# A change to a kernel

A Trainium2 kernel in Tile for eight cores. Each change is traced through the code before it is run; then its result is given, and at the end why.

## The inputs

From the reference program:

~~~python
kernel_name = 'mk_vit_tower_d1_tok_img768_r4_17e925'
~~~

The reference program's inputs, by name, type and shape, before any split over the cores:

~~~text
x: bfloat16 [64, 224, 224, 3]
L0_tok_W: bfloat16 [3840, 192]
L0_tok_b: bfloat16 [192]
L0_attn_w_attn: bfloat16 [192, 576]
L0_attn_b_attn: bfloat16 [576]
L0_attn_w_proj: bfloat16 [192, 192]
L0_attn_b_proj: bfloat16 [192]
L0_attn_rel_emb: bfloat16 [511, 16]
L0_ffn_Wqk: bfloat16 [192, 384]
L0_ffn_bqk: bfloat16 [384]
L0_ffn_Wv: bfloat16 [3, 192, 64]
L0_ffn_bv: bfloat16 [3, 64]
L0_ffn_conv_w: bfloat16 [64, 1, 3]
L0_ffn_conv_b: bfloat16 [64]
L0_ffn_glob: bfloat16 [4, 64]
L0_ffn_pos_bias: bfloat16 [64, 64]
L0_ffn_Wg1: bfloat16 [192, 32]
L0_ffn_bg1: bfloat16 [32]
L0_ffn_Wg2: bfloat16 [32, 3]
L0_ffn_bg2: bfloat16 [3]
L0_ffn_Wp: bfloat16 [192, 192]
L0_ffn_bp: bfloat16 [192]
~~~

## The kernel

This version passes the check below. Parts that the changes do not touch are left out, as marked.

~~~python
from concourse import mybir
BF = mybir.dt.bfloat16
F32 = mybir.dt.float32
FR = mybir.dt.float32r
AF = mybir.ActivationFunctionType
OP = mybir.AluOpType
AX = mybir.AxisListType
def input_shard_spec():
    return {"x": (("core_a", "core_b", "hbm"), None, None, None)}
def kernel(tc, ins, outs):
    nc = tc.nc
    V, S, G, PE = nc.vector, nc.scalar, nc.gpsimd, nc.tensor
    x, out = ins["x"], outs[0]
    NP = 4
    with (
        tc.sbuf_pool(name="cst", bufs=1) as cst,
        tc.sbuf_pool(name="big", bufs=1) as big,
        tc.sbuf_pool(name="wk", bufs=2) as wk,
        tc.sbuf_pool(name="st2", bufs=1) as st2,
        tc.psum_pool(name="psS", bufs=1) as psS,
        tc.psum_pool(name="psY", bufs=1) as psY,
        tc.psum_pool(name="psF", bufs=2) as psF,
        tc.psum_pool(name="psP", bufs=1) as psP,
    ):
        cur = [None]
        turn = [0]
        def mmt(shape=(128, 512), dt=F32):
            turn[0] += 1
            pool = cur[0] or (psF, psF, psP)[turn[0] % 3]
            return pool.tile(list(shape), dt, name="mm", tag="mm")
        st_cm = tc.sbuf_pool(name="st", bufs=1)
        st = st_cm.__enter__()
        Wt = st.tile([128, 2, 5, 576], BF, name="Wt")
        xs = [[st.tile([112, 8, 336], BF, name=f"xs{h}{q}") for q in range(2)] for h in range(2)]
# ... lines 35 to 42 left out
        def load192(name, src, cols, eng):
            r1 = cst.tile([128, cols], BF, name=name + "_r1")
            r2 = cst.tile([128, cols], BF, name=name + "_r2")
            eng.dma_start(out=r1[:], in_=src[0:128, :])
            eng.dma_start(out=r2[0:64, :], in_=src[128:192, :])
            eng.dma_start(out=r2[64:128, :], in_=src[128:192, :])
            return r1, r2
        rows = cst.tile([16, 192], BF, name="rows")
        G.memset(rows[:], 0.0)
        rel = cst.tile([98, 2, 16], BF, name="rel")
        G.memset(rel[:], 0.0)
        ident = cst.tile([128, 128], BF, name="ident")
        G.memset(ident[:], 1.0)
        G.affine_select(out=ident[:], in_=ident[:], pattern=[[1, 128]], compare_op=OP.is_equal, fill=0.0, base=0, channel_multiplier=-1)
# ... lines 57 to 69 left out
        wv1 = cst.tile([128, 3, 64], BF, name="wv_r1")
        wv2 = cst.tile([128, 3, 64], BF, name="wv_r2")
# ... lines 72 to 77 left out
        def loadb(name, src, n):
            t = cst.tile([98, n], BF, name=name)
            nc.sync.dma_start(out=t[:], in_=src.broadcast_to([98, n]))
            return t
# ... lines 82 to 86 left out
        msk = cst.tile([128, 4], F32, name="msk")
        for i, (d, e) in enumerate(((16, 0), (16, 1), (8, 0), (8, 1))):
            V.tensor_reduce(out=msk[:, i:i + 1], in_=ident[:].rearrange("p (a e d) -> p a e d", e=2, d=d)[:, :, e, :], axis=AX.XY, op=OP.add)
        ones = cst.tile([128, 128], BF, name="ones")
        V.memset(ones[:], 1.0)
        onesA = cst.tile([128, 128], BF, name="onesA")
        V.memset(onesA[:], 0.0)
        V.memset(onesA[0:64, :], 1.0)
        onesAB = cst.tile([128, 2], BF, name="onesAB")
# ... lines 96 to 98 left out
        nhalf = cst.tile([98, 4], F32, name="nhalf")
        V.memset(nhalf[:], -0.5)
        zer = cst.tile([128, 192], BF, name="zer")
        V.memset(zer[:], 0.0)
        I1 = cst.tile([128, 192], FR, name="I1")
        I2A = cst.tile([128, 192], FR, name="I2A")
        I2B = cst.tile([128, 192], FR, name="I2B")
# ... lines 106 to 108 left out
        V.tensor_copy(I2A[0:64, 128:192], ident[0:64, 0:64])
        V.tensor_copy(I2B[64:128, 128:192], ident[64:128, 64:128])
        xT = st2.tile([128, 6, 8, 14, 14], BF, name="xT")
        xr = [st.tile([112, 14, 384], BF, name=f"xr{h}") for h in range(2)]
        n = 0
        for h in range(2):
            for q in range(2):
                rv = xr[h][:, 7 * q:7 * q + 7].rearrange("p g (i e) -> p g i e", i=8)
# ... lines 117 to 124 left out
                for c in range(3):
                    tp = mmt((128, 7, 112), BF)
                    for g in range(7):
                        PE.transpose(tp[:, g, :], xr[h][:, 7 * q + g].rearrange("p (u c) -> p c u", c=3)[:, c], ident[0:112, 0:112])
                    dst = xT[:, h * 3 + c, :, 7 * q:7 * q + 7, :]
                    src = tp[:].rearrange("p g (b i) -> p b g i", b=8)
                    if n % 2 == 0:
                        V.tensor_copy(dst, src)
# ... lines 133 to 135 left out
        wM = [[st2.tile([128, 576], BF, name=f"wM{h}{i}") for i in range(2)] for h in range(2)]
        wL = [st.tile([128, 2, 576], BF, name=f"wL{h}") for h in range(2)]
        wR = [st.tile([128, 2, 576], BF, name=f"wR{h}") for h in range(2)]
        for h in range(2):
            w = [Wt[:, h, s] for s in range(5)]
            s12 = st.tile([128, 576], F32, name=f"s12_{h}")
            s34 = st.tile([128, 576], F32, name=f"s34_{h}")
            V.tensor_add(s12[:], w[1], w[2])
            G.tensor_add(s34[:], w[3], w[4])
            V.tensor_add(s12[:], s12[:], w[0])
            V.tensor_add(s12[:], s12[:], s34[:])
# ... lines 147 to 150 left out
        pb = mmt()
# ... lines 152 to 154 left out
        bc = cst.tile([128, 32], F32, name="bc")
        V.tensor_copy(bc[:], pb[:, 0:32])
        def bcol(i, t):
            return bc[:, 16 * t + i:16 * t + i + 1]
        bqm = cst.tile([128, 2, 2], F32, name="bqm")
        for t in range(2):
            for e in range(2):
                V.tensor_mul(bqm[:, t, e:e + 1], bcol(0, t), msk[:, e:e + 1])
        def lost_sets():
            for h in range(2):
                er = 0 if h == 0 else 13
                rest = slice(1, 14) if h == 0 else slice(0, 13)
                allr = slice(0, 14)
                lost = (2, 4) if h == 0 else (1, 3)
                sets = [(h, Wt[:, h, s], allr) for s in lost]
                for i, s in enumerate((3, 4)):
                    sets.append((2, wL[h][:, i], rest if s in lost else allr))
                for i, s in enumerate((1, 2)):
                    sets.append((3, wR[h][:, i], rest if s in lost else allr))
                for c in range(3):
                    for i, (sd, w_, rr) in enumerate(sets):
                        xk = xT[:, 3 * h + c]
                        z = xk[:, :, rr, er] if sd < 2 else xk[:, :, 0 if sd == 2 else 13, rr]
                        yield sd, w_[:, 192 * c:192 * c + 192], rr, z, h == 0 and c == 0 and i == 0, h == 1 and c == 2 and i == 5
        Cs1 = cst.tile([128, 4, 8, 14], F32, name="Cs1")
        Cs2 = cst.tile([128, 4, 4, 14], F32, name="Cs2")
# ... lines 181 to 193 left out
        hT = [big.tile([128, 588], FR, name=f"h_{p}") for p in range(NP)]
        def embed(p):
            h_ = hT[p]
            mats = [(k, i, wM[k // 3][i][:, 192 * (k % 3):192 * (k % 3) + 192]) for k in range(6) for i in range(2)]
            I_ = mmt()
            for n_, (k, i, w_) in enumerate(mats):
                PE.matmul(I_[:, 0:392], lhsT=w_[:, 0:128], rhs=xT[:, k, 2 * p:2 * p + 2], start=n_ == 0, stop=n_ == 11)
            V.tensor_scalar(out=h_[:, 0:392].rearrange("p (b i j) -> p b i j", b=2, i=14), in0=I_[:, 0:392].rearrange("p (b j i) -> p b i j", b=2, i=14), scalar1=bcol(6, 0), scalar2=None, op0=OP.add)
            yield
            J_ = mmt()
            for n_, (k, i, w_) in enumerate(mats):
                for ab in range(2):
                    PE.matmul(J_[64 * ab:64 * ab + 64, 0:196], lhsT=w_[:, 128:192], rhs=xT[:, k, 2 * p + ab], start=n_ == 0, stop=n_ == 11)
            S.activation(out=h_[:, 392:588].rearrange("p (i j) -> p i j", i=14), in_=J_[:, 0:196].rearrange("p (j i) -> p i j", i=14), func=AF.Identity, bias=bcol(6, 1))
            if p == 0:
                yield
            hv1 = h_[:, 0:392].rearrange("p (b i j) -> p b i j", b=2, i=14)
            hv2 = h_[:, 392:588].rearrange("p (i j) -> p i j", i=14)
            for s in range(4):
                for hv, cs in ((hv1, Cs1[:, s, 2 * p:2 * p + 2]), (hv2, Cs2[:, s, p])):
                    a = hv[..., 13 * s, :] if s < 2 else hv[..., 13 * (s - 2)]
                    (V if p == 0 and hv is hv1 else G).tensor_sub(a, a, cs)
            yield
# ... lines 217 to 221 left out
        def make(name, r1, r2, cols, center):
            k1 = cst.tile([128, cols], BF, name=name + "_k1") if center else r1
            kA = cst.tile([128, cols], BF, name=name + "_kA")
            kB = cst.tile([128, cols], BF, name=name + "_kB")
            G.memset(kA[64:128, :], 0.0)
            G.memset(kB[0:64, :], 0.0)
            if not center:
                G.tensor_copy(kA[0:64, :], r2[0:64])
                G.tensor_copy(kB[64:128, :], r2[64:128])
                return k1, kA, kB
            for c0 in range(0, cols, 288):
                c1 = min(cols, c0 + 288)
                w = c1 - c0
                pm = mmt()
                PE.matmul(pm[:, 0:w], lhsT=ones[:], rhs=r1[:, c0:c1], start=True, stop=False)
                PE.matmul(pm[:, 0:w], lhsT=onesA[:], rhs=r2[:, c0:c1], start=False, stop=True)
                V.scalar_tensor_tensor(out=k1[:, c0:c1], in0=pm[:, 0:w], scalar=-1.0 / 192, in1=r1[:, c0:c1], op0=OP.mult, op1=OP.add)
                V.scalar_tensor_tensor(out=kA[0:64, c0:c1], in0=pm[0:64, 0:w], scalar=-1.0 / 192, in1=r2[0:64, c0:c1], op0=OP.mult, op1=OP.add)
                V.scalar_tensor_tensor(out=kB[64:128, c0:c1], in0=pm[64:128, 0:w], scalar=-1.0 / 192, in1=r2[64:128, c0:c1], op0=OP.mult, op1=OP.add)
            return k1, kA, kB
        def second(name, W, c0):
            k1, kA, kB = W
            t = cst.tile([128, 3, 128], BF, name=name + "_P")
            cs = slice(c0 + 128, c0 + 192)
            G.memset(t[:], 0.0)
            G.tensor_copy(t[:, 0, 0:64], k1[:, cs])
            G.tensor_copy(t[:, 1, 64:128], k1[:, cs])
            G.tensor_copy(t[0:64, 2, 0:64], kA[0:64, cs])
            G.tensor_copy(t[64:128, 2, 64:128], kB[64:128, cs])
            return t
        Watt = make("watt", watt1[:], watt2[:], 576, True)
        Pq, Pk = second("aq", Watt, 0), second("ak", Watt, 192)
        rel8 = cst.tile([98, 2, 8, 16], BF, name="rel8")
# ... lines 255 to 259 left out
        relT = cst.tile([128, 2, 196], F32, name="relT")
        for t in range(2):
            V.tensor_scalar(out=relT[:, t], in0=pr[:, 0:196], scalar1=bcol(1, t), scalar2=None, op0=OP.add)
        vaug = [cst.tile([98, 2, 12, 17], BF, name=f"vaug{i}") for i in range(4)]
        vaf = [cst.tile([98, 2, 3, 65], BF, name=f"vaf{i}") for i in range(4)]
# ... lines 265 to 268 left out
        ra = cst.tile([98, 8, 24], F32, name="ra")
        rf = cst.tile([98, 8, 6], F32, name="rf")
        def lin(W, P, c0, r1, r2, p1, p2, mid=None):
            k1, kA, kB = W
            PE.matmul(p1, lhsT=k1[:, c0:c0 + 128], rhs=r1, start=True, stop=False)
            if mid is not None:
                mid()
            PE.matmul(p1[:, 0], lhsT=kA[:, c0:c0 + 128], rhs=r2, start=False, stop=False)
            PE.matmul(p1[:, 1], lhsT=kB[:, c0:c0 + 128], rhs=r2, start=False, stop=True)
            PE.matmul(p2, lhsT=P[:, 0], rhs=r1[:, 0], start=True, stop=False)
            PE.matmul(p2, lhsT=P[:, 1], rhs=r1[:, 1], start=False, stop=False)
            PE.matmul(p2, lhsT=P[:, 2], rhs=r2, start=False, stop=True)
        def v1v(t):
            return t[:, 0:392].rearrange("p (b t) -> p b t", b=2)
        def square(h, name):
            sqc[0] += 1
            sq = sql[sqc[0] % len(sql)]
            S.activation(out=sq[:, 0:588], in_=h[:], func=AF.Square)
            return sq
        sql = [cst.tile([128, 618], BF, name=f"sq{i}") for i in range(3)]
        sqc = [0]
        hbl = [cst.tile([128, 618], BF, name=f"hb{i}") for i in range(2)]
        for t in sql + hbl:
            G.memset(t[:, 588:618], 0.0)
        def token_sums(o, src, w, wAB, n):
            for f in range(2):
                for b in range(2):
                    PE.matmul(o[:, 2 * f + b], lhsT=src[:, 196 * b + 98 * f:196 * b + 98 * f + n], rhs=w, start=True, stop=False)
                    PE.matmul(o[:, 2 * f + b], lhsT=src[:, 392 + 98 * f:392 + 98 * f + n], rhs=wAB[:, b], start=False, stop=True)
        def rstd_of(s1, s2):
            m = wk.tile([98, 4], F32, name="lm")
            e = wk.tile([98, 4], F32, name="le")
            r = wk.tile([98, 4], F32, name="lr")
            rb = wk.tile([98, 4, 64], BF, name="lrb")
            V.tensor_scalar(out=m[:], in0=s1, scalar1=1.0 / 192, scalar2=None, op0=OP.mult)
            V.tensor_scalar(out=e[:], in0=s2, scalar1=1.0 / 192, scalar2=1e-5, op0=OP.mult, op1=OP.add)
            V.tensor_mul(m[:], m[:], m[:])
            V.tensor_sub(e[:], e[:], m[:])
            G.tensor_tensor(out=r[:], in0=e[:], in1=nhalf[:], op=OP.pow)
            V.tensor_copy(rb[:], r[:].rearrange("p (t o) -> p t o", o=1).broadcast_to([98, 4, 64]))
            return r, rb
        def normalise(h, rb, name):
            p1, p2 = mmt(), mmt()
            for f in range(2):
                for b in range(2):
                    PE.matmul(p1[:, 196 * b + 98 * f:196 * b + 98 * f + 98], lhsT=rb[:, 2 * f + b, 0:1].broadcast_to([98, 128]), rhs=ident[0:98, 0:98], start=True, stop=True)
                PE.matmul(p2[:, 98 * f:98 * f + 98], lhsT=rb[:, 2 * f:2 * f + 2].rearrange("p a b -> p (a b)"), rhs=ident[0:98, 0:98], start=True, stop=True)
            n = wk.tile([128, 588], BF, name=name)
            V.tensor_mul(n[:, 0:392], h[:, 0:392], p1[:, 0:392])
            V.tensor_mul(n[:, 392:588], h[:, 392:588], p2[:, 0:196])
            return n[:, 0:392].rearrange("p (b t) -> p b t", b=2), n[:, 392:588]
        ptl = [[cst.tile([98, 2, 324], BF, name=f"pt{i}_{k}") for i in range(n)] for k, n in enumerate((5, 3))]
        ptc = [0, 0]
        for t in ptl[0] + ptl[1]:
            G.memset(t[:, :, 294:324], 0.0)
        def scores(units, scale, kind=0):
            s = psS.tile([98, 4, 512], F32, name="s")
            for r, (k, q) in enumerate(units):
                PE.matmul(s[:, r, 0:196], lhsT=k[:, 0:98], rhs=q, start=True, stop=True)
            for r, (k, q) in enumerate(units):
                PE.matmul(s[:, r, 196:294], lhsT=k[:, 98:196], rhs=q[:, 98:196], start=True, stop=True)
            pts = []
            for r in range(0, len(units), 2):
                ptc[kind] += 1
                pt = ptl[kind][ptc[kind] % len(ptl[kind])]
                S.activation(out=pt[:, :, 0:294], in_=s[:, r:r + 2, 0:294], func=AF.Exp, scale=scale)
                d = pt[:, :, 0:294].rearrange("p r (z t) -> p r z t", z=3)[:, :, 0:3:2]
                G.affine_select(out=d, in_=d, pattern=[[0, 2], [0, 2], [1, 98]], compare_op=OP.is_ge, fill=0.0, base=0, channel_multiplier=-1)
                pts += [pt[:, 0], pt[:, 1]]
            return pts
        def pv(yd, i, pt, va):
            PE.matmul(yd[:, 0, i], lhsT=pt[:, 0:128], rhs=va[:, 0, i], start=True, stop=True)
            PE.matmul(yd[:, 1, i], lhsT=pt[:, 98:226], rhs=va[:, 0, i], start=True, stop=False)
            PE.matmul(yd[:, 1, i], lhsT=pt[:, 196:324], rhs=va[:, 1, i], start=False, stop=True)
        def to_features(tk, name):
            tp = mmt((128, 588), BF)
            for i in range(3):
                for f in range(2):
                    PE.transpose(tp[:, 196 * i + 98 * f:196 * i + 98 * f + 98], tk[:, f, 128 * i:128 * i + 128], ident[0:98, 0:98])
            y = wk.tile([128, 588], BF, name=name)
            S.copy(y[:], tp[:])
            return y[:, 0:392].rearrange("p (b t) -> p b t", b=2), y[:, 392:588]
        def scale_tokens(tk, b, ydh, rr, d):
            nh = 192 // d
            yv = ydh.rearrange("p (f h) d -> p f h d", f=2)
            rv = rr.rearrange("p (f h o) -> p f h o", f=2, o=1)
            for h0, h1, o in ((0, 128 // d, 128 * b), (128 // d, nh, 256 + 64 * b)):
                V.tensor_mul(
                    tk[:, :, o:o + (h1 - h0) * d].rearrange("p f (h d) -> p f h d", d=d),
                    yv[:, :, h0:h1, 0:d],
                    rv[:, :, h0:h1].broadcast_to([98, 2, h1 - h0, d]),
                )
        st_a = {}
        def pre(p):
            h = hT[p]
            sq = square(h, "sq")
            ps = mmt()
            s1 = ps[:, 0:4].rearrange("p (t o) -> p t o", o=1)
            s2 = ps[:, 8:12].rearrange("p (t o) -> p t o", o=1)
            hb = hbl[p % 2]
            G.tensor_copy(hb[:, 0:588], h[:])
            token_sums(s1, hb, ones[:, 0:1], onesAB[:].rearrange("p (a o) -> p a o", o=1), 128)
            token_sums(s2, sq, ones[:, 0:1], onesAB[:].rearrange("p (a o) -> p a o", o=1), 128)
            r, rb = rstd_of(s1[0:98, :, 0], s2[0:98, :, 0])
            yield
            n1, n2 = normalise(h, rb, "n")
            yield
            pq1, pq2 = mmt(), mmt()
            lin(Watt, Pq, 0, n1, n2, v1v(pq1), pq2[:, 0:196])
            Q = []
            for e in range(2):
                a = wk.tile([128, 2, 196], BF, name=f"qa{e}")
                b = wk.tile([128, 196], BF, name=f"qb{e}")
                V.tensor_scalar(out=a[:].rearrange("p b t -> p (b t)"), in0=pq1[:, 0:392], scalar1=bcol(0, 0), scalar2=msk[:, e:e + 1], op0=OP.add, op1=OP.mult)
                S.activation(out=b[:], in_=pq2[:, 0:196], func=AF.Identity, bias=bqm[:, 1, e:e + 1], scale=msk[:, e:e + 1])
                Q.append((a, b))
            yield
            pk1, pk2 = mmt(), mmt()
            lin(Watt, Pk, 192, n1, n2, v1v(pk1), pk2[:, 0:196])
            k1 = wk.tile([128, 2, 196], BF, name="k1")
            k2 = wk.tile([128, 196], BF, name="k2")
            V.tensor_add(k1[:], v1v(pk1), relT[:, 0:1].broadcast_to([128, 2, 196]))
            V.tensor_add(k2[:], pk2[:, 0:196], relT[:, 1])
            yield
            for b in range(2):
                pvv = mmt()
                for hf in range(2):
                    o = pvv[0:98, 192 * hf:192 * hf + 192]
                    ts = slice(98 * hf, 98 * hf + 98)
                    PE.matmul(o, lhsT=n1[:, b, ts], rhs=Watt[0][:, 384:576], start=True, stop=False)
                    PE.matmul(o, lhsT=n2[:, ts], rhs=Watt[1 + b][:, 384:576], start=False, stop=True)
                va = vaug[2 * (p % 2) + b]
                S.copy(va[:].rearrange("p f h d -> p (f h) d")[:, :, 0:16], pvv[0:98, 0:384].rearrange("p (g d) -> p g d", d=16))
                yield
            st_a[p] = (Q, k1, k2)
        st_g = {}
        def attention1(p):
            h = hT[p]
            Q, k1, k2 = st_a[p]
            tk = wk.tile([98, 2, 384], BF, name="yt")
            for b in range(2):
                va = vaug[2 * (p % 2) + b]
                ydt = psY.tile([128, 512], F32, name="ydt")
                yd = ydt[:, 0:408].rearrange("p (f h d) -> p f h d", f=2, h=12)
                jobs = [[(e, j, 2 * j + e, True) for j in range(4)] for e in range(2)]
                jobs.append([(e, 2 * b + i, 8 + 2 * i + e, False) for e in range(2) for i in range(2)])
                for job in jobs:
                    units = []
                    for e, j, hd, t1 in job:
                        rs = slice(32 * j, 32 * j + 32)
                        units.append((k1[rs, b], Q[e][0][rs, b]) if t1 else (k2[rs], Q[e][1][rs]))
                    for (e, j, hd, t1), pt in zip(job, scores(units, 0.25)):
                        pv(yd, hd, pt, va)
                    yield
                rr = ra[:, 2 * p + b]
                ydh = ydt[0:98, 0:408].rearrange("p (g d) -> p g d", d=17)
                V.reciprocal(rr, ydh[:, :, 16])
                scale_tokens(tk, b, ydh, rr, 16)
                yield
            st_y[p] = tk
        st_y = {}
        def project(p):
            h = hT[p]
            y1, y2 = to_features(st_y[p], "yT")
            pr1, pr2 = mmt(), mmt()
            lin(Wpr, Ppr, 0, y1, y2, v1v(pr1), pr2[:, 0:196])
            g = wk.tile([128, 588], FR, name="g")
            V.scalar_tensor_tensor(out=g[:, 0:392], in0=pr1[:, 0:392], scalar=bpj[:, 0:1], in1=h[:, 0:392], op0=OP.add, op1=OP.add)
            V.scalar_tensor_tensor(out=g[:, 392:588], in0=pr2[:, 0:196], scalar=bpj[:, 1:2], in1=h[:, 392:588], op0=OP.add, op1=OP.add)
            st_g[p] = g
            yield
        def gate(a):
            V.tensor_add(a[:], a[:], bg1v)
            pz = wk.tile([98, 4, 3, 32], F32, name="gp")
            for t in range(4):
                V.scalar_tensor_tensor(out=pz[:, t], in0=a[:, t:t + 1, :].broadcast_to([98, 3, 32]), scalar=0.0, in1=wg2v[:, t], op0=OP.max, op1=OP.mult)
            L = wk.tile([98, 4, 3], F32, name="L")
            V.tensor_reduce(out=L[:].rearrange("p t e -> p (t e)"), in_=pz[:].rearrange("p t e j -> p (t e) j"), axis=AX.X, op=OP.add)
            V.tensor_add(L[:], L[:], bg2v)
            m = wk.tile([98, 4], F32, name="gm")
            mb = lambda z: z[:].rearrange("p (t o) -> p t o", o=1).broadcast_to([98, 4, 3])
            def softmax(dst, src, keep=None):
                V.tensor_reduce(out=m[:], in_=src[:], axis=AX.X, op=OP.max)
                V.tensor_sub(dst[:], src[:], mb(m))
                S.activation(out=dst[:], in_=dst[:], func=AF.Exp)
                if keep is not None:
                    V.tensor_mul(dst[:], dst[:], keep[:])
                V.tensor_reduce(out=m[:], in_=dst[:], axis=AX.X, op=OP.add)
                V.reciprocal(m[:], m[:])
                V.tensor_mul(dst[:], dst[:], mb(m))
            g = wk.tile([98, 4, 3], F32, name="gg")
            softmax(g, L)
            c = wk.tile([98, 4, 3], F32, name="gc")
            V.tensor_tensor(out=c[:, :, 0:2], in0=g[:, :, 1:3], in1=g[:, :, 0:1].broadcast_to([98, 4, 2]), op=OP.is_le)
            V.tensor_tensor(out=c[:, :, 2:3], in0=g[:, :, 2:3], in1=g[:, :, 1:2], op=OP.is_le)
            nn = wk.tile([98, 4, 3], F32, name="gn")
            V.tensor_scalar(out=nn[:], in0=c[:], scalar1=-1.0, scalar2=1.0, op0=OP.mult, op1=OP.add)
            kp = wk.tile([98, 4, 3], F32, name="gk")
# ... lines 467 to 469 left out
            w = wk.tile([98, 4, 3], F32, name="gw")
            softmax(w, g, kp)
            return w
        def ffn(p, cc):
# ... lines 474 to 482 left out
            ga = wk.tile([98, 4, 32], F32, name="ga")
# ... lines 484 to 486 left out
            yield
            pq1, pq2 = mmt(), mmt()
            v = v1v(pq1)
            def taps():
                for i, (k1_, kA, kB) in enumerate(Wtap):
                    so, si = (slice(1, 196), slice(0, 195)) if i == 0 else (slice(0, 195), slice(1, 196))
                    PE.matmul(v[:, :, so], lhsT=k1_[:], rhs=n1[:, :, si], start=False, stop=False, skip_group_check=True)
                    PE.matmul(v[:, 0, so], lhsT=kA[:], rhs=n2[:, si], start=False, stop=False, skip_group_check=True)
                    PE.matmul(v[:, 1, so], lhsT=kB[:], rhs=n2[:, si], start=False, stop=False, skip_group_check=True)
            lin(Wqk, Pfq, 0, n1, n2, v, pq2[:, 0:196], mid=taps)
            q1 = wk.tile([128, 2, 196], BF, name="fq1")
            q2 = wk.tile([128, 196], BF, name="fq2")
            V.tensor_scalar(out=q1[:].rearrange("p b t -> p (b t)"), in0=pq1[:, 0:392], scalar1=bq2[:, 0:1], scalar2=None, op0=OP.add)
            V.tensor_scalar(out=q1[0:64, :, 0], in0=q1[0:64, :, 0], scalar1=edge[:, 0:1], scalar2=None, op0=OP.subtract)
            V.tensor_scalar(out=q1[0:64, :, 195], in0=q1[0:64, :, 195], scalar1=edge[:, 1:2], scalar2=None, op0=OP.subtract)
            S.activation(out=q2[:], in_=pq2[:, 0:196], func=AF.Identity, bias=bq2[:, 1:2])
            yield
            pk1, pk2 = mmt(), mmt()
            lin(Wqk, Pfk, 192, n1, n2, v1v(pk1), pk2[:, 0:196])
            k1 = wk.tile([128, 2, 196], BF, name="fk1")
            k2 = wk.tile([128, 196], BF, name="fk2")
            V.tensor_scalar(out=k1[:].rearrange("p b t -> p (b t)"), in0=pk1[:, 0:392], scalar1=bcol(5, 0), scalar2=None, op0=OP.add)
            S.activation(out=k2[:], in_=pk2[:, 0:196], func=AF.Identity, bias=bcol(5, 1))
# ... lines 510 to 526 left out
            tk = wk.tile([98, 2, 384], BF, name="ct")
            pt1 = scores([(k1[64 * r:64 * r + 64, b], q1[64 * r:64 * r + 64, b]) for b in range(2) for r in range(2)], 0.125, 1)
            pt2 = scores([(k2[64 * r:64 * r + 64], q2[64 * r:64 * r + 64]) for r in range(2)], 0.125, 1)
            yield
            for b in range(2):
                ydt = mmt()
                yd = ydt[:, 0:390].rearrange("p (f e d) -> p f e d", f=2, e=3)
                for e in range(2):
                    pv(yd, e, pt1[2 * b + e], vv[b])
                pv(yd, 2, pt2[b], vv[b])
# ... lines 537 to 540 left out
                wr = wk.tile([98, 6], F32, name=f"wr{b}")
# ... lines 542 to 546 left out
            ob = big.tile([98, 2, 384], BF, name=f"ob{p}")
# ... lines 548 to 562 left out
            yield
        def weave(*gens):
            live = [[g, n, 0, pool] for g, n, pool in gens]
            while live:
                e = min(live, key=lambda e: (e[2] + 0.5) / e[1])
                cur[0] = e[3]
                try:
                    next(e[0])
                    e[2] += 1
                except StopIteration:
                    live.remove(e)
                cur[0] = None
        def drain(g):
            for _ in g:
                pass
# ... lines 578 to 580 left out
        bvb = cst.tile([128, 2], BF, name="bvb")
# ... lines 582 to 590 left out
        bpj = cst.tile([128, 2], F32, name="bpj")
# ... lines 592 to 594 left out
        def ffn_weights():
            nonlocal Wqk, Wv, Wp, Wg, WgAB, Pfq, Pfk, Wtap, edge, bq2
            Wqk = make("wqk", wqk1[:], wqk2[:], 384, True)
            Pfq, Pfk = second("fq", Wqk, 0), second("fk", Wqk, 192)
            yield
            pm = mmt()
            PE.matmul(pm[:, 0:32], lhsT=ones[:], rhs=wg1[:], start=True, stop=False)
            PE.matmul(pm[:, 0:32], lhsT=onesA[:], rhs=wg2_[:], start=False, stop=True)
            Wg = cst.tile([128, 34], FR, name="Wg")
            WgAB = cst.tile([128, 2, 34], FR, name="WgAB")
            V.tensor_copy(Wg[:, 32:34], ones[:, 0:2])
            V.tensor_copy(WgAB[:].rearrange("p a b -> p (a b)"), zer[:, 0:68])
            V.tensor_copy(WgAB[0:64, 0, 32:34], ones[0:64, 0:2])
            V.tensor_copy(WgAB[64:128, 1, 32:34], ones[64:128, 0:2])
            V.scalar_tensor_tensor(out=Wg[:, 0:32], in0=pm[:, 0:32], scalar=-1.0 / 192, in1=wg1[:], op0=OP.mult, op1=OP.add)
            V.scalar_tensor_tensor(out=WgAB[0:64, 0, 0:32], in0=pm[0:64, 0:32], scalar=-1.0 / 192, in1=wg2_[0:64], op0=OP.mult, op1=OP.add)
            V.scalar_tensor_tensor(out=WgAB[64:128, 1, 0:32], in0=pm[64:128, 0:32], scalar=-1.0 / 192, in1=wg2_[64:128], op0=OP.mult, op1=OP.add)
            yield
            cw = cst.tile([128, 3, 64], F32, name="cw")
            pcw = mmt()
            cwr = cst.tile([16, 3, 128], BF, name="cwr")
            for j in range(3):
                V.tensor_copy(cwr[:, j, :], ident[0:16, 10 + j:11 + j].broadcast_to([16, 128]))
                PE.matmul(pcw[:, 64 * j:64 * j + 64], lhsT=cwr[:, j, :], rhs=rows[:, 0:64], start=True, stop=True)
            V.tensor_copy(cw[:].rearrange("p a b -> p (a b)"), pcw[:, 0:192])
            yield
            Wtap = []
            for j in (0, 2):
                ks = []
                for i, k in enumerate(Wqk):
                    t = cst.tile([128, 128], BF, name=f"tap{j}_{i}")
                    G.memset(t[:, 64:128], 0.0)
                    G.tensor_mul(t[:, 0:64], k[:, 0:64], cw[:, j, :])
                    ks.append(t)
                Wtap.append(ks)
            for k in Wqk:
                G.tensor_mul(k[:, 0:64], k[:, 0:64], cw[:, 1, :])
            yield
            edge = cst.tile([64, 2], F32, name="edge")
            V.tensor_mul(edge[:, 0:1], bc[0:64, 4:5], bc[0:64, 10:11])
            V.tensor_mul(edge[:, 1:2], bc[0:64, 4:5], bc[0:64, 12:13])
            bq2 = cst.tile([128, 2], F32, name="bq2")
            V.tensor_copy(bq2[:, 0:1], bcol(4, 0))
            V.tensor_copy(bq2[:, 1:2], bcol(4, 1))
            V.tensor_mul(bq2[0:64, 0:1], bq2[0:64, 0:1], bc[0:64, 11:12])
            V.tensor_add(bq2[0:64, 0:1], bq2[0:64, 0:1], edge[:, 0:1])
            V.tensor_add(bq2[0:64, 0:1], bq2[0:64, 0:1], edge[:, 1:2])
            V.tensor_add(bq2[0:64, 0:1], bq2[0:64, 0:1], bc[0:64, 8:9])
            Wv = make("wv", wv1[:].rearrange("p e d -> p (e d)"), wv2[:].rearrange("p e d -> p (e d)"), 192, True)
            yield
            Wp = make("wp", wp1[:], wp2[:], 192, False)
            yield
        Wqk = Wv = Wp = Wg = WgAB = Pfq = Pfk = Wtap = edge = bq2 = None
        bg2v = bg2r[:].rearrange("p (o e) -> p o e", o=1).broadcast_to([98, 4, 3])
        bg1v = bg1r[:].rearrange("p (o e) -> p o e", o=1).broadcast_to([98, 4, 32])
        wg2v = wg2r[:].rearrange("p (o j e) -> p o e j", o=1, e=3).broadcast_to([98, 4, 3, 32])
        bvf = bvr[:].rearrange("p (e d) -> p e d", e=3)
        bpf = bpr[:].rearrange("p (o e) -> p o e", o=1).broadcast_to([98, 2, 192])
        st_cm.__exit__(None, None, None)
        rc_cm = tc.sbuf_pool(name="rc", bufs=1, reuse_waits="tile")
        rc = rc_cm.__enter__()
        recv = [rc.tile([98, 8, 768], BF, name=f"recv{i}") for i in range(NP)]
        o_ = out.rearrange("(r j b) (p h) d -> j b p r (h d)", r=8, j=NP, h=2)
        with tc.collective(replica_groups=[list(range(8))], shared_outs=[r[:] for r in recv], sems=NP) as cc:
            weave((attention1(0), 8, psF), (ffn_weights(), 6, psF), (pre(1), 6, psP), (embed(2), 2, psP))
            weave((attention1(1), 8, psF), (ffn(0, cc), 17, psF), (pre(2), 6, psP), (embed(3), 2, psP))
            weave((attention1(2), 8, psF), (ffn(1, cc), 17, psF), (pre(3), 6, psP))
            weave((attention1(3), 8, psF), (ffn(2, cc), 17, psF))
# ... lines 663 to 665 left out
~~~

## The check

Each version is built for the chip and then run in the instruction-level simulator with its race detector on. The run must end, and the outputs must be finite and agree with the reference within bounds. A version can fail by a data race, a semaphore race, a deadlock, NaN or inf, wrong values, a read of memory that it has not written, or a refusal by the build. The simulator fills memory that was never written with NaN and refuses most reads of bytes that still belong to an earlier tile. Tile gives a tile its slot at its first write; tiles of one tag take their slots in the order in which the code first writes them, while other ready work may be reordered; a deadlock over slots is found when the kernel is built.

## Change 1, to the kernel above

~~~diff
--- before.py
+++ after.py
@@ -17,16 +17,16 @@
         tc.sbuf_pool(name="big", bufs=1) as big,
         tc.sbuf_pool(name="wk", bufs=2) as wk,
         tc.sbuf_pool(name="st2", bufs=1) as st2,
-        tc.psum_pool(name="psS", bufs=1) as psS,
+        tc.psum_pool(name="psS", bufs=3) as psS,
         tc.psum_pool(name="psY", bufs=1) as psY,
         tc.psum_pool(name="psF", bufs=2) as psF,
-        tc.psum_pool(name="psP", bufs=1) as psP,
+        tc.psum_pool(name="psP", bufs=2) as psP,
     ):
         cur = [None]
         turn = [0]
         def mmt(shape=(128, 512), dt=F32):
             turn[0] += 1
-            pool = cur[0] or (psF, psF, psP)[turn[0] % 3]
+            pool = cur[0] or (psF, psP)[turn[0] % 2]
             return pool.tile(list(shape), dt, name="mm", tag="mm")
         st_cm = tc.sbuf_pool(name="st", bufs=1)
         st = st_cm.__enter__()
@@ -85,7 +85,9 @@
         bvr = loadb("bvr", ins["L0_ffn_bv"].rearrange("(o e) d -> o (e d)", o=1), 192)
         bpr = loadb("bpr", ins["L0_ffn_bp"].rearrange("(r c) -> r c", r=1), 192)
         msk = cst.tile([128, 4], F32, name="msk")
-        for i, (d, e) in enumerate(((16, 0), (16, 1), (8, 0), (8, 1))):
+        mskh = cst.tile([128, 8], F32, name="mskh")
+        V.tensor_reduce(out=mskh[:], in_=ident[:].rearrange("p (h d) -> p h d", d=16), axis=AX.X, op=OP.add)
+        for i, d, e in ((2, 8, 0), (3, 8, 1)):
             V.tensor_reduce(out=msk[:, i:i + 1], in_=ident[:].rearrange("p (a e d) -> p a e d", e=2, d=d)[:, :, e, :], axis=AX.XY, op=OP.add)
         ones = cst.tile([128, 128], BF, name="ones")
         V.memset(ones[:], 1.0)
@@ -109,11 +111,11 @@
         V.tensor_copy(I2A[0:64, 128:192], ident[0:64, 0:64])
         V.tensor_copy(I2B[64:128, 128:192], ident[64:128, 64:128])
         xT = st2.tile([128, 6, 8, 14, 14], BF, name="xT")
-        xr = [st.tile([112, 14, 384], BF, name=f"xr{h}") for h in range(2)]
         n = 0
         for h in range(2):
             for q in range(2):
-                rv = xr[h][:, 7 * q:7 * q + 7].rearrange("p g (i e) -> p g i e", i=8)
+                xr = st.tile([112, 7, 384], BF, name="xr", bufs=2)
+                rv = xr[:].rearrange("p g (i e) -> p g i e", i=8)
                 sv = xs[h][q][:].rearrange("p i (g e) -> p g i e", g=7)
                 if q == 0:
                     V.tensor_copy(rv, sv)
@@ -125,7 +127,7 @@
                 for c in range(3):
                     tp = mmt((128, 7, 112), BF)
                     for g in range(7):
-                        PE.transpose(tp[:, g, :], xr[h][:, 7 * q + g].rearrange("p (u c) -> p c u", c=3)[:, c], ident[0:112, 0:112])
+                        PE.transpose(tp[:, g, :], xr[:, g].rearrange("p (u c) -> p c u", c=3)[:, c], ident[0:112, 0:112])
                     dst = xT[:, h * 3 + c, :, 7 * q:7 * q + 7, :]
                     src = tp[:].rearrange("p g (b i) -> p b g i", b=8)
                     if n % 2 == 0:
@@ -138,8 +140,8 @@
         wR = [st.tile([128, 2, 576], BF, name=f"wR{h}") for h in range(2)]
         for h in range(2):
             w = [Wt[:, h, s] for s in range(5)]
-            s12 = st.tile([128, 576], F32, name=f"s12_{h}")
-            s34 = st.tile([128, 576], F32, name=f"s34_{h}")
+            s12 = st.tile([128, 576], F32, name="s12", bufs=1)
+            s34 = st.tile([128, 576], F32, name="s34", bufs=1)
             V.tensor_add(s12[:], w[1], w[2])
             G.tensor_add(s34[:], w[3], w[4])
             V.tensor_add(s12[:], s12[:], w[0])
@@ -156,10 +158,6 @@
         V.tensor_copy(bc[:], pb[:, 0:32])
         def bcol(i, t):
             return bc[:, 16 * t + i:16 * t + i + 1]
-        bqm = cst.tile([128, 2, 2], F32, name="bqm")
-        for t in range(2):
-            for e in range(2):
-                V.tensor_mul(bqm[:, t, e:e + 1], bcol(0, t), msk[:, e:e + 1])
         def lost_sets():
             for h in range(2):
                 er = 0 if h == 0 else 13
@@ -268,11 +266,9 @@
             G.memset(t[:, :, :, 64], 1.0)
         ra = cst.tile([98, 8, 24], F32, name="ra")
         rf = cst.tile([98, 8, 6], F32, name="rf")
-        def lin(W, P, c0, r1, r2, p1, p2, mid=None):
+        def lin(W, P, c0, r1, r2, p1, p2):
             k1, kA, kB = W
             PE.matmul(p1, lhsT=k1[:, c0:c0 + 128], rhs=r1, start=True, stop=False)
-            if mid is not None:
-                mid()
             PE.matmul(p1[:, 0], lhsT=kA[:, c0:c0 + 128], rhs=r2, start=False, stop=False)
             PE.matmul(p1[:, 1], lhsT=kB[:, c0:c0 + 128], rhs=r2, start=False, stop=True)
             PE.matmul(p2, lhsT=P[:, 0], rhs=r1[:, 0], start=True, stop=False)
@@ -317,29 +313,37 @@
             V.tensor_mul(n[:, 0:392], h[:, 0:392], p1[:, 0:392])
             V.tensor_mul(n[:, 392:588], h[:, 392:588], p2[:, 0:196])
             return n[:, 0:392].rearrange("p (b t) -> p b t", b=2), n[:, 392:588]
-        ptl = [[cst.tile([98, 2, 324], BF, name=f"pt{i}_{k}") for i in range(n)] for k, n in enumerate((5, 3))]
+        ptl = [[cst.tile([98, 422], BF, name=f"pt{i}_{k}") for i in range(n)] for k, n in enumerate((7, 5))]
         ptc = [0, 0]
+        kal = [cst.tile([128, 618], BF, name=f"ka{i}") for i in range(2)]
+        fkl = [cst.tile([128, 618], BF, name=f"fk{i}") for i in range(2)]
         for t in ptl[0] + ptl[1]:
-            G.memset(t[:, :, 294:324], 0.0)
-        def scores(units, scale, kind=0):
-            s = psS.tile([98, 4, 512], F32, name="s")
-            for r, (k, q) in enumerate(units):
-                PE.matmul(s[:, r, 0:196], lhsT=k[:, 0:98], rhs=q, start=True, stop=True)
-            for r, (k, q) in enumerate(units):
-                PE.matmul(s[:, r, 196:294], lhsT=k[:, 98:196], rhs=q[:, 98:196], start=True, stop=True)
-            pts = []
-            for r in range(0, len(units), 2):
-                ptc[kind] += 1
-                pt = ptl[kind][ptc[kind] % len(ptl[kind])]
-                S.activation(out=pt[:, :, 0:294], in_=s[:, r:r + 2, 0:294], func=AF.Exp, scale=scale)
-                d = pt[:, :, 0:294].rearrange("p r (z t) -> p r z t", z=3)[:, :, 0:3:2]
-                G.affine_select(out=d, in_=d, pattern=[[0, 2], [0, 2], [1, 98]], compare_op=OP.is_ge, fill=0.0, base=0, channel_multiplier=-1)
-                pts += [pt[:, 0], pt[:, 1]]
-            return pts
-        def pv(yd, i, pt, va):
-            PE.matmul(yd[:, 0, i], lhsT=pt[:, 0:128], rhs=va[:, 0, i], start=True, stop=True)
-            PE.matmul(yd[:, 1, i], lhsT=pt[:, 98:226], rhs=va[:, 0, i], start=True, stop=False)
-            PE.matmul(yd[:, 1, i], lhsT=pt[:, 196:324], rhs=va[:, 1, i], start=False, stop=True)
+            G.memset(t[:, 196:422], 0.0)
+        for t in kal + fkl:
+            G.memset(t[:, 588:618], 0.0)
+        qfl = [cst.tile([128, 6, 196], BF, name=f"qf{i}") for i in range(2)]
+        for t in qfl:
+            G.memset(t[0:64, 2:4], 0.0)
+            G.memset(t[0:64, 5], 0.0)
+            G.memset(t[64:128, 0:2], 0.0)
+            G.memset(t[64:128, 4], 0.0)
+        def probs(mms, diag, n, scale, kind=0):
+            s = psS.tile([128, 512], F32, name="s")
+            for c0, k, q in mms:
+                w = 1
+                for z in q.shape[1:]:
+                    w *= z
+                PE.matmul(s[:, c0:c0 + w], lhsT=k, rhs=q, start=True, stop=True)
+            ptc[kind] += 1
+            pt = ptl[kind][ptc[kind] % len(ptl[kind])]
+            S.activation(out=pt[:, 0:n], in_=s[0:98, 0:n], func=AF.Exp, scale=scale)
+            d = pt[:, 0:n].rearrange("p (z t) -> p z t", t=98)[:, 0::diag]
+            G.affine_select(out=d, in_=d, pattern=[[0, n // 98 // diag], [1, 98]], compare_op=OP.is_ge, fill=0.0, base=0, channel_multiplier=-1)
+            return pt
+        def pv(yd, i, pa, ca, pb, cb, va):
+            PE.matmul(yd[:, 0, i], lhsT=pa[:, ca:ca + 128], rhs=va[:, 0, i], start=True, stop=True)
+            PE.matmul(yd[:, 1, i], lhsT=pa[:, ca + 98:ca + 226], rhs=va[:, 0, i], start=True, stop=False)
+            PE.matmul(yd[:, 1, i], lhsT=pb[:, cb:cb + 128], rhs=va[:, 1, i], start=False, stop=True)
         def to_features(tk, name):
             tp = mmt((128, 588), BF)
             for i in range(3):
@@ -375,20 +379,21 @@
             yield
             pq1, pq2 = mmt(), mmt()
             lin(Watt, Pq, 0, n1, n2, v1v(pq1), pq2[:, 0:196])
-            Q = []
-            for e in range(2):
-                a = wk.tile([128, 2, 196], BF, name=f"qa{e}")
-                b = wk.tile([128, 196], BF, name=f"qb{e}")
-                V.tensor_scalar(out=a[:].rearrange("p b t -> p (b t)"), in0=pq1[:, 0:392], scalar1=bcol(0, 0), scalar2=msk[:, e:e + 1], op0=OP.add, op1=OP.mult)
-                S.activation(out=b[:], in_=pq2[:, 0:196], func=AF.Identity, bias=bqm[:, 1, e:e + 1], scale=msk[:, e:e + 1])
-                Q.append((a, b))
+            qs = wk.tile([128, 588], BF, name="qs")
+            V.tensor_scalar(out=qs[:, 0:392], in0=pq1[:, 0:392], scalar1=bcol(0, 0), scalar2=None, op0=OP.add)
+            S.activation(out=qs[:, 392:588], in_=pq2[:, 0:196], func=AF.Identity, bias=bcol(0, 1))
+            Q1 = wk.tile([128, 8, 2, 196], BF, name="Q1")
+            Q2 = wk.tile([128, 8, 196], BF, name="Q2")
+            for i in range(8):
+                V.tensor_scalar(out=Q1[:, i].rearrange("p b t -> p (b t)"), in0=qs[:, 0:392], scalar1=mskh[:, i:i + 1], scalar2=None, op0=OP.mult)
+            for i in range(8):
+                V.tensor_scalar(out=Q2[:, i], in0=qs[:, 392:588], scalar1=mskh[:, i:i + 1], scalar2=None, op0=OP.mult)
             yield
             pk1, pk2 = mmt(), mmt()
             lin(Watt, Pk, 192, n1, n2, v1v(pk1), pk2[:, 0:196])
-            k1 = wk.tile([128, 2, 196], BF, name="k1")
-            k2 = wk.tile([128, 196], BF, name="k2")
-            V.tensor_add(k1[:], v1v(pk1), relT[:, 0:1].broadcast_to([128, 2, 196]))
-            V.tensor_add(k2[:], pk2[:, 0:196], relT[:, 1])
+            k = kal[p % 2]
+            V.tensor_add(k[:, 0:392].rearrange("p (b t) -> p b t", b=2), v1v(pk1), relT[:, 0:1].broadcast_to([128, 2, 196]))
+            V.tensor_add(k[:, 392:588], pk2[:, 0:196], relT[:, 1])
             yield
             for b in range(2):
                 pvv = mmt()
@@ -400,25 +405,23 @@
                 va = vaug[2 * (p % 2) + b]
                 S.copy(va[:].rearrange("p f h d -> p (f h) d")[:, :, 0:16], pvv[0:98, 0:384].rearrange("p (g d) -> p g d", d=16))
                 yield
-            st_a[p] = (Q, k1, k2)
+            st_a[p] = (Q1, Q2, k)
         st_g = {}
         def attention1(p):
             h = hT[p]
-            Q, k1, k2 = st_a[p]
+            Q1, Q2, k = st_a[p]
             tk = wk.tile([98, 2, 384], BF, name="yt")
             for b in range(2):
                 va = vaug[2 * (p % 2) + b]
                 ydt = psY.tile([128, 512], F32, name="ydt")
                 yd = ydt[:, 0:408].rearrange("p (f h d) -> p f h d", f=2, h=12)
-                jobs = [[(e, j, 2 * j + e, True) for j in range(4)] for e in range(2)]
-                jobs.append([(e, 2 * b + i, 8 + 2 * i + e, False) for e in range(2) for i in range(2)])
-                for job in jobs:
-                    units = []
-                    for e, j, hd, t1 in job:
-                        rs = slice(32 * j, 32 * j + 32)
-                        units.append((k1[rs, b], Q[e][0][rs, b]) if t1 else (k2[rs], Q[e][1][rs]))
-                    for (e, j, hd, t1), pt in zip(job, scores(units, 0.25)):
-                        pv(yd, hd, pt, va)
+                for g in range(3):
+                    Q = Q1[:, 4 * g:4 * g + 4, b] if g < 2 else Q2[:, 4 * b:4 * b + 4]
+                    o = 196 * b if g < 2 else 392
+                    pa = [probs([(0, k[:, o:o + 128], Q[:, 2 * i:2 * i + 2])], 2, 392, 0.25) for i in range(2)]
+                    pb = probs([(0, k[:, o + 98:o + 226], Q[:, :, 98:196])], 1, 392, 0.25)
+                    for i in range(4):
+                        pv(yd, 4 * g + i, pa[i // 2], 196 * (i % 2), pb, 98 * i, va)
                     yield
                 rr = ra[:, 2 * p + b]
                 ydh = ydt[0:98, 0:408].rearrange("p (g d) -> p g d", d=17)
@@ -486,27 +489,25 @@
             n1, n2 = normalise(g, rb, "nf")
             yield
             pq1, pq2 = mmt(), mmt()
-            v = v1v(pq1)
-            def taps():
-                for i, (k1_, kA, kB) in enumerate(Wtap):
-                    so, si = (slice(1, 196), slice(0, 195)) if i == 0 else (slice(0, 195), slice(1, 196))
-                    PE.matmul(v[:, :, so], lhsT=k1_[:], rhs=n1[:, :, si], start=False, stop=False, skip_group_check=True)
-                    PE.matmul(v[:, 0, so], lhsT=kA[:], rhs=n2[:, si], start=False, stop=False, skip_group_check=True)
-                    PE.matmul(v[:, 1, so], lhsT=kB[:], rhs=n2[:, si], start=False, stop=False, skip_group_check=True)
-            lin(Wqk, Pfq, 0, n1, n2, v, pq2[:, 0:196], mid=taps)
-            q1 = wk.tile([128, 2, 196], BF, name="fq1")
-            q2 = wk.tile([128, 196], BF, name="fq2")
-            V.tensor_scalar(out=q1[:].rearrange("p b t -> p (b t)"), in0=pq1[:, 0:392], scalar1=bq2[:, 0:1], scalar2=None, op0=OP.add)
-            V.tensor_scalar(out=q1[0:64, :, 0], in0=q1[0:64, :, 0], scalar1=edge[:, 0:1], scalar2=None, op0=OP.subtract)
-            V.tensor_scalar(out=q1[0:64, :, 195], in0=q1[0:64, :, 195], scalar1=edge[:, 1:2], scalar2=None, op0=OP.subtract)
-            S.activation(out=q2[:], in_=pq2[:, 0:196], func=AF.Identity, bias=bq2[:, 1:2])
+            lin(Wqk, Pfq, 0, n1, n2, v1v(pq1), pq2[:, 0:196])
+            qf = qfl[p % 2]
+            qr = wk.tile([64, 2, 196], BF, name="qr")
+            V.tensor_scalar(out=qr[:].rearrange("p b t -> p (b t)"), in0=pq1[0:64, 0:392], scalar1=bc[0:64, 4:5], scalar2=None, op0=OP.add)
+            V.tensor_scalar(out=qf[64:128, 2:4].rearrange("p b t -> p (b t)"), in0=pq1[64:128, 0:392], scalar1=bc[64:128, 4:5], scalar2=None, op0=OP.add)
+            S.activation(out=qf[0:64, 4], in_=pq2[0:64, 0:196], func=AF.Identity, bias=bc[0:64, 20:21])
+            S.activation(out=qf[64:128, 5], in_=pq2[64:128, 0:196], func=AF.Identity, bias=bc[64:128, 20:21])
+            q0 = wk.tile([64, 2, 196], F32, name="q0")
+            ctap = lambda j: bc[0:64, 10 + j:11 + j]
+            V.tensor_scalar(out=q0[:], in0=qr[:], scalar1=ctap(1), scalar2=bc[0:64, 8:9], op0=OP.mult, op1=OP.add)
+            V.scalar_tensor_tensor(out=q0[:, :, 1:196], in0=qr[:, :, 0:195], scalar=ctap(0), in1=q0[:, :, 1:196], op0=OP.mult, op1=OP.add)
+            V.scalar_tensor_tensor(out=qf[0:64, 0:2, 0:195], in0=qr[:, :, 1:196], scalar=ctap(2), in1=q0[:, :, 0:195], op0=OP.mult, op1=OP.add)
+            V.tensor_copy(qf[0:64, 0:2, 195], q0[:, :, 195])
             yield
             pk1, pk2 = mmt(), mmt()
             lin(Wqk, Pfk, 192, n1, n2, v1v(pk1), pk2[:, 0:196])
-            k1 = wk.tile([128, 2, 196], BF, name="fk1")
-            k2 = wk.tile([128, 196], BF, name="fk2")
-            V.tensor_scalar(out=k1[:].rearrange("p b t -> p (b t)"), in0=pk1[:, 0:392], scalar1=bcol(5, 0), scalar2=None, op0=OP.add)
-            S.activation(out=k2[:], in_=pk2[:, 0:196], func=AF.Identity, bias=bcol(5, 1))
+            k = fkl[p % 2]
+            V.tensor_scalar(out=k[:, 0:392], in0=pk1[:, 0:392], scalar1=bcol(5, 0), scalar2=None, op0=OP.add)
+            S.activation(out=k[:, 392:588], in_=pk2[:, 0:196], func=AF.Identity, bias=bcol(5, 1))
             yield
             vv = []
             for b in range(2):
@@ -525,15 +526,19 @@
             wev = we[:].rearrange("p (f b) e -> p f b e", b=2)
             yield
             tk = wk.tile([98, 2, 384], BF, name="ct")
-            pt1 = scores([(k1[64 * r:64 * r + 64, b], q1[64 * r:64 * r + 64, b]) for b in range(2) for r in range(2)], 0.125, 1)
-            pt2 = scores([(k2[64 * r:64 * r + 64], q2[64 * r:64 * r + 64]) for r in range(2)], 0.125, 1)
+            q01 = qf[:, 0:4].rearrange("p (e b) t -> p e b t", b=2)
+            pa = [probs([(0, k[:, 196 * b:196 * b + 128], q01[:, :, b])], 2, 392, 0.125, 1) for b in range(2)]
+            pb = probs([(196 * b, k[:, 196 * b + 98:196 * b + 226], q01[:, :, b, 98:196]) for b in range(2)], 1, 392, 0.125, 1)
+            yield
+            pa2 = probs([(0, k[:, 392:520], qf[:, 4:6])], 2, 392, 0.125, 1)
+            pb2 = probs([(0, k[:, 490:618], qf[:, 4:6, 98:196])], 1, 196, 0.125, 1)
             yield
             for b in range(2):
                 ydt = mmt()
                 yd = ydt[:, 0:390].rearrange("p (f e d) -> p f e d", f=2, e=3)
                 for e in range(2):
-                    pv(yd, e, pt1[2 * b + e], vv[b])
-                pv(yd, 2, pt2[b], vv[b])
+                    pv(yd, e, pa[b], 196 * e, pb, 196 * b + 98 * e, vv[b])
+                pv(yd, 2, pa2, 196 * b, pb2, 98 * b, vv[b])
                 yield
                 rr = rf[:, 2 * p + b]
                 ydh = ydt[0:98, 0:390].rearrange("p (g d) -> p g d", d=65)
@@ -593,7 +598,7 @@
         V.tensor_add(bpj[:, 1:2], pbq[:, 0:1], bcol(3, 1))
         drain(embed(1))
         def ffn_weights():
-            nonlocal Wqk, Wv, Wp, Wg, WgAB, Pfq, Pfk, Wtap, edge, bq2
+            nonlocal Wqk, Wv, Wp, Wg, WgAB, Pfq, Pfk
             Wqk = make("wqk", wqk1[:], wqk2[:], 384, True)
             Pfq, Pfk = second("fq", Wqk, 0), second("fk", Wqk, 192)
             yield
@@ -610,41 +615,11 @@
             V.scalar_tensor_tensor(out=WgAB[0:64, 0, 0:32], in0=pm[0:64, 0:32], scalar=-1.0 / 192, in1=wg2_[0:64], op0=OP.mult, op1=OP.add)
             V.scalar_tensor_tensor(out=WgAB[64:128, 1, 0:32], in0=pm[64:128, 0:32], scalar=-1.0 / 192, in1=wg2_[64:128], op0=OP.mult, op1=OP.add)
             yield
-            cw = cst.tile([128, 3, 64], F32, name="cw")
-            pcw = mmt()
-            cwr = cst.tile([16, 3, 128], BF, name="cwr")
-            for j in range(3):
-                V.tensor_copy(cwr[:, j, :], ident[0:16, 10 + j:11 + j].broadcast_to([16, 128]))
-                PE.matmul(pcw[:, 64 * j:64 * j + 64], lhsT=cwr[:, j, :], rhs=rows[:, 0:64], start=True, stop=True)
-            V.tensor_copy(cw[:].rearrange("p a b -> p (a b)"), pcw[:, 0:192])
-            yield
-            Wtap = []
-            for j in (0, 2):
-                ks = []
-                for i, k in enumerate(Wqk):
-                    t = cst.tile([128, 128], BF, name=f"tap{j}_{i}")
-                    G.memset(t[:, 64:128], 0.0)
-                    G.tensor_mul(t[:, 0:64], k[:, 0:64], cw[:, j, :])
-                    ks.append(t)
-                Wtap.append(ks)
-            for k in Wqk:
-                G.tensor_mul(k[:, 0:64], k[:, 0:64], cw[:, 1, :])
-            yield
-            edge = cst.tile([64, 2], F32, name="edge")
-            V.tensor_mul(edge[:, 0:1], bc[0:64, 4:5], bc[0:64, 10:11])
-            V.tensor_mul(edge[:, 1:2], bc[0:64, 4:5], bc[0:64, 12:13])
-            bq2 = cst.tile([128, 2], F32, name="bq2")
-            V.tensor_copy(bq2[:, 0:1], bcol(4, 0))
-            V.tensor_copy(bq2[:, 1:2], bcol(4, 1))
-            V.tensor_mul(bq2[0:64, 0:1], bq2[0:64, 0:1], bc[0:64, 11:12])
-            V.tensor_add(bq2[0:64, 0:1], bq2[0:64, 0:1], edge[:, 0:1])
-            V.tensor_add(bq2[0:64, 0:1], bq2[0:64, 0:1], edge[:, 1:2])
-            V.tensor_add(bq2[0:64, 0:1], bq2[0:64, 0:1], bc[0:64, 8:9])
             Wv = make("wv", wv1[:].rearrange("p e d -> p (e d)"), wv2[:].rearrange("p e d -> p (e d)"), 192, True)
             yield
             Wp = make("wp", wp1[:], wp2[:], 192, False)
             yield
-        Wqk = Wv = Wp = Wg = WgAB = Pfq = Pfk = Wtap = edge = bq2 = None
+        Wqk = Wv = Wp = Wg = WgAB = Pfq = Pfk = None
         bg2v = bg2r[:].rearrange("p (o e) -> p o e", o=1).broadcast_to([98, 4, 3])
         bg1v = bg1r[:].rearrange("p (o e) -> p o e", o=1).broadcast_to([98, 4, 32])
         wg2v = wg2r[:].rearrange("p (o j e) -> p o e j", o=1, e=3).broadcast_to([98, 4, 3, 32])
@@ -656,7 +631,7 @@
         recv = [rc.tile([98, 8, 768], BF, name=f"recv{i}") for i in range(NP)]
         o_ = out.rearrange("(r j b) (p h) d -> j b p r (h d)", r=8, j=NP, h=2)
         with tc.collective(replica_groups=[list(range(8))], shared_outs=[r[:] for r in recv], sems=NP) as cc:
-            weave((attention1(0), 8, psF), (ffn_weights(), 6, psF), (pre(1), 6, psP), (embed(2), 2, psP))
+            weave((attention1(0), 8, psF), (ffn_weights(), 4, psF), (pre(1), 6, psP), (embed(2), 2, psP))
             weave((attention1(1), 8, psF), (ffn(0, cc), 17, psF), (pre(2), 6, psP), (embed(3), 2, psP))
             weave((attention1(2), 8, psF), (ffn(1, cc), 17, psF), (pre(3), 6, psP))
             weave((attention1(3), 8, psF), (ffn(2, cc), 17, psF))
~~~

### Trace

1. Hunks in order.
   - Pools: psS goes to three buffers and psP to two; `mmt` alternates psF and psP when `cur[0]` is None.
   - `mskh` [128,8] is new; `msk` columns 0 and 1 lose their writer.
   - `xr` becomes a [112,7,384] tile per (h,q), tag "xr", two slots.
   - `s12`, `s34`: one tag and one slot each.
   - `bqm` is removed; `lin` loses `mid`.
   - `ptl` is now 7 and 5 tiles of [98,422]; `kal`, `fkl`, `qfl` are new; `scores` becomes `probs`; `pv` gets two sources.
   - `pre`: `qs`, `Q1`, `Q2`, `kal`. `attention1`: three groups of four heads.
   - `ffn`: the convolution moves from weights onto q; keys go to `fkl`; five `probs` calls.
   - `ffn_weights` drops taps, `edge`, `bq2`; its weave count is 4.

2. PSUM size. The old `s` [98,4,512] F32 took 8 KiB, four banks; with psY 1, psF 2, psP 1 that is eight. The new `s` [128,512] F32 is one bank: 3 + 1 + 2 + 2 = 8. The largest "mm" tile is 2 KiB, one bank. It fits exactly.

3. Can the new rotation starve a slot? With `cur` None, calls 1, 2, 3, 4 take psP, psF, psP, psF, so a slot returns four calls later; formerly it was three. Inside a weave, `pre` has two psP slots for `pq1, pq2`, and ffn keeps its two in psF. No slot returns sooner than before, so the unseen callers lose nothing.

4. Masks. `ident` viewed as (h d), d=16, reduced over d gives `mskh[p,h]` = 1 when p//16 = h. The printed readers of `msk[:, 0:2]` were `bqm` and the `Q` loop, both removed. Lines 255 to 259 and 265 to 268 are unseen; no printed line reads columns 0 or 1.

5. `xr`. 384 = 8·48 and 336 = 7·48, so `rv` and `sv` are both [112,7,8,48]. `xr[:, g]` split as (u c) with c=3 gives [112,128] per c. Tiles go (0,0), (0,1), (1,0), (1,1); the third first write waits for the transposes of the first, which depend on nothing later. The other branch of `if q == 0` is left out.

6. `s12`, `s34`: does one slot jam? The h=1 write waits for the h=0 readers in lines 147 to 150, unseen. In the printed part nothing after the loop names them, and the h=0 chain needs nothing from h=1. No cycle appears.

7. SBUF space. Growth per partition: wk gains (1176+6272+3136+784+1568)·2 = 25872 and loses 5880·2 = 11760, so +14112. cst: ptl 12·844 = 10128 against 8·1296 = 10368; kal and fkl 4·1236 = 4944; qfl 2·2352 = 4704; taps, cw, cwr and small tiles give back about 3.1 KB; net about +6.3 KB. st loses 10752 (xr) and 4608 (s12, s34), 15360 in all. The rest of st printed is 11520 + 21504 + 9216, so st is at least 57600, above recv's 4·12288 = 49152. Net is about +5 KB at the peak. A rough sum of printed tiles is near 211 KB against about 208 KiB (212992 bytes) usable, as the Trainium skill gives it. Left-out tiles prevent an exact total; this stays an open risk of refusal.

8. Heads in `attention1`. The old head 2j+e sat in rows 32j+16e, which is p//16. New: g<2, head 4g+i uses `Q1[:, 4g+i, b]`, masked to rows of that head, against all 128 rows of k. For g=2, batch b has rows 64b to 64b+63, masks 4b to 4b+3, heads 8 to 11. Both agree.

9. Column ranges. `pa`: keys o to o+127, rhs [128,2,196], 392 columns. `pb`: keys o+98 to o+225, rhs [128,4,98], 392 columns. For o=392 the last read is 490:618, whose tail 588:618 is zeroed by the memset. For o=0 the extra keys are batch 1's tokens, written and finite; output rows 98 to 127 are dropped by `s[0:98, 0:n]`. The flat out with multi-dim rhs has the form `embed` uses.

10. Causal masks. `pa`: four blocks of 98, step 2 picks blocks 0 and 2, queries 0 to 97 against keys 0 to 97: t−j ≥ 0. `pb`: step 1, four blocks of queries and keys 98 to 195. Pattern counts 4//2 = 2 and 4//1 = 4 match. `pb2`: n=196, two blocks.

11. `pv` reads. i=1: `pa` 196:324 and 294:422; i=3: `pb` 294:422. Exp wrote 0:392, the memset wrote 196:422. `pb2` with b=1 reads 98:226; 196:226 holds zeros or finite residue of an earlier use, reaching only output rows 98 to 127. Nothing unwritten is read.

12. Could a later `start=True` split a pair in `ydt`? The second half of head i needs `pb`, while head i+1's first matmul needs only `pa`, ready earlier. If it moved between, its start would clear the bank's bits (quadrant-wide, per the Trainium skill) and the partial sum would be overwritten. Two TensorE instructions on one bank of one tile keep queue order under Tile, and TensorE completes matmuls in program order. The pair stays intact.

13. Buffer reuse. Kind 0 uses three of seven per group; kind 1 uses exactly five per ffn (pa, pa, pb, pa2, pb2), all distinct until `pv`. Slots of "s" are freed by Exp, which waits on its own score matmul and on earlier `pv` reads. `Q1` has two slots: pre(2) runs with attention1(1) and waits for attention1(0). `kal[p % 2]` alternates alike.

14. ffn q. The zeros are rows 0:64 of 2:4 and 5, and rows 64:128 of 0:2 and 4; data fills the complements: `qf[64:128, 2:4]`, `qf[0:64, 4]`, `qf[64:128, 5]`, `qf[0:64, 0:2]`. All six columns are written on 128 rows. `q01` as (e b) gives columns 196e, matching `pv(yd, e, pa[b], 196 * e, ...)`; `pb` writes 196b+98e, matching too.

15. Convolution. Old: tap 0 maps input t−1 to t, tap 2 maps t+1, the centre uses column 11, bias is column 8, with edge bias subtracted at 0 and 195. New: `q0 = qr*ctap(1)+bc[8]`; `q0[1:196]` adds `qr[0:195]·ctap(0)`; the result at 0:195 adds `qr[1:196]·ctap(2)`; 195 is copied. The bias is inside `qr`, so the ends lack the missing tap's bias, which is what the edges did. Column 20 is `bcol(4,1)`. Scalars are F32 [64,1] pairs of one dtype; SBUF inputs start at partition 0 together. Each instruction has one PSUM input at most. The operands are legal.

16. Removed code. `Wqk` is no longer multiplied by the centre tap, consistent with the tap on q. Pfq never carried taps. `ffn_weights` now yields four times; the weave number only sets pacing. All its outputs exist before ffn(0).

17. Weighing. Arithmetic, masks, first writes and slots close. The riskiest new access is `pv` with a `pb` that arrives later than `pa`, closed by queue order on one bank. What remains open is SBUF space and unseen readers of removed names. The forecast is a pass, with a build refusal for space as the main alternative.

Verdict before the run: it passes the check (chance of passing: 82 in 100).

### Result

The version passed the check.

## Why change 1 passed

A near version read memory that it had not written, or went out of bounds:

~~~text
concourse.bass_interp.WorkerFailure: Worker process crashed during simulation: 1 (exit code 1), 2 (exit code 1), 3 (exit code 1), 4 (exit code 1), 5 (exit code 1), 6 (exit code 1), 7 (exit code 1), 8 (exit code 1)
Worker 1 raised RuntimeError: Attempt to read data for sbuf tensor pt0_1_605 (id: 94) accessed memory that's partially uninitialized
(The other workers' errors are in this exception's `raised`, and on stderr.)
~~~

From that version to this one:

~~~diff
--- before.py
+++ after.py
@@ -319,5 +319,5 @@
         fkl = [cst.tile([128, 618], BF, name=f"fk{i}") for i in range(2)]
         for t in ptl[0] + ptl[1]:
-            G.memset(t[:, 392:422], 0.0)
+            G.memset(t[:, 196:422], 0.0)
         for t in kal + fkl:
             G.memset(t[:, 588:618], 0.0)
~~~

The place most easily broken is the short probability tile. `pb2` calls `probs` with n=196, so Exp writes only `pt[:, 0:n]`, columns 0 to 195. `pv(yd, 2, pa2, 196 * b, pb2, 98 * b, vv[b])` at b=1 then loads `pb[:, cb:cb + 128]`, columns 98 to 225. Columns 196 to 225 need another writer, and `G.memset(t[:, 196:422], 0.0)` is it.

The near version cleared only `392:422`. `ptc[kind]` rises before the index is taken, and one `ffn` makes five kind-1 calls, so they take tiles 1, 2, 3, 4, 0. The fifth, `pb2`, always lands on index 0, which only ever receives 196 columns from Exp. The message names `pt0_1_605` and calls it "partially uninitialized": that tile, kind 1, index 0. The reading matmul is not named, but the b=1 `pv` is the likely one, since at b=0 the read ends at column 127.

The deciding rule comes from the message and the check: a matmul reads every column of its operand, even those feeding only output rows 98 to 127, which `ydt[0:98, 0:390]` discards. By the code the stray bytes would not reach a used row on a chip (not run).

The trace in hindsight. Step 11 decided it: it set 98:226 against the 196:422 memset.

Two details are false. Step 11: "zeros or finite residue of an earlier use"; five calls per `ffn`, as step 13 counts, always put `pb2` on index 0, so 196:226 holds zeros only. Step 9: "For o=0 the extra keys are batch 1's tokens"; that is true of `pb` (196 to 225), while for `pa` the extra keys 98 to 127 are batch 0's own.

Step 7's differences recount to 14112 + 6336 − 15360 = 5088 bytes; its "near 211 KB" was a rough sum, and the pass settles that doubt. Steps 4, 5 and 6 leaned on left-out lines; the pass settles those too.

To carry over. When operands of padded width are cut from a rotating buffer, work out which buffer index each call gets and check that the calls landing there, plus the initial memset, write every column the widest read covers. In a plain matmul, an operand column that feeds only discarded output rows still counts as read in the simulator.
